# A change to a kernel

A Trainium2 kernel in raw Bass. Each change is traced through the code before it is run; then its result is given, and at the end why.

## The inputs

From the reference program:

~~~python
kernel_name = 'mk_gnn_resnorm_d2_gnn_r8_b2e21c'
~~~

The reference program's inputs, by name, type and shape:

~~~text
x: float32 [12500, 128]
src: int32 [212500]
dst: int32 [212500]
edge_type_8: int32 [212500]
edge_weight: float32 [212500]
L0_gnn_W_msg: float32 [128, 128]
L0_gnn_b_msg: float32 [128]
L0_gnn_W_out: float32 [128, 128]
L0_gnn_b_out: float32 [128]
L1_gnn_w1: float32 [8, 128, 128]
L1_gnn_sl1: float32 [128, 128]
L1_gnn_b1: float32 [128]
L1_gnn_w2: float32 [8, 128, 128]
L1_gnn_sl2: float32 [128, 128]
L1_gnn_b2: float32 [128]
~~~

## The kernel

This version passes the check below. Parts that the changes do not touch are left out, as marked.

~~~python
from contextlib import ExitStack
import concourse.bass as bass
from concourse import mybir
P = 128
F32 = mybir.dt.float32
I32 = mybir.dt.int32
ALU = mybir.AluOpType
ACT = mybir.ActivationFunctionType
AX = mybir.AxisListType.X
UNROLL = 4
TPG = 8
HALF = TPG // 2
GROUP = TPG * P
ROWS = 104
NO_NODE = float(1 << 20)
LN_EPS = 1e-5
class Block:
    def __init__(self, b, first, u):
        self.b = b
        self.n = b + first
        self.u = u % UNROLL
class At:
    def __init__(self, s, u):
        self.s = s
        self.u = u
        self.static = isinstance(s, int)
    def block(self, behind, count, first=0):
        if self.static and not 0 <= self.s + self.u - behind < count:
            return None
        return Block(self.s + (self.u - behind), first, self.u - behind)
    def group(self, q, per_step, count, first=0):
        g = self.s * per_step + (self.u * per_step + q)
        if self.static and not 0 <= g < count:
            return None
        return Block(g, first, self.u * per_step + q)
def pipeline(eng, emit, steps, full):
    lo = -(-(full[0] + UNROLL) // UNROLL)
    hi = max(full[1] // UNROLL, lo)
    for s in range(lo * UNROLL):
        emit(At(s - s % UNROLL, s % UNROLL))
    if hi > lo:
        with eng.Fori(lo, hi) as i:
            for u in range(UNROLL):
                emit(At(i * UNROLL, u))
    for s in range(hi * UNROLL, steps):
        emit(At(s - s % UNROLL, s % UNROLL))
def need(eng, sem, value):
    if isinstance(value, int) and value <= 0:
        return
    eng.wait_ge(sem, value)
def build(nc, x, src, dst, edge_type, edge_weight, W_msg, b_msg, W_out, b_out,
          w1, sl1, b1, w2, sl2, b2, out):
    N, D = x.shape
    E = src.shape[0]
    R = w1.shape[0]
    assert D == P
    BLOCKS = -(-N // P)
    NP = BLOCKS * P
    TAIL = N - (BLOCKS - 1) * P
    GROUPS = -(-(-(-E // GROUP)) // UNROLL) * UNROLL
    EXTRA = -(-BLOCKS // UNROLL) * UNROLL
    SLOTS = -(-(GROUPS + EXTRA) // ROWS) * ROWS
    CHUNKS = SLOTS // ROWS
    assert GROUPS == 2 * ROWS and UNROLL % 2 == 0
    LAG = -(-(GROUPS // 2 * P - N) // P) + 1
    RD = R * D
    H = RD // 2
    ctx = ExitStack()
    with ctx:
        def sb(name, shape, dt=F32):
            return ctx.enter_context(nc.sbuf_tensor(name, shape, dt))
        def sem(name):
            return ctx.enter_context(nc.semaphore(name))
        def ring_sems(name, n):
            return [sem(f"{name}{i}") for i in range(n)]
        msg_table = nc.dram_tensor("msg_table", (NP, D), F32, kind="Internal").ap()
        rel_tables = [nc.dram_tensor(f"rel_table{i}", (NP * R, D), F32, kind="Internal").ap()
                      for i in range(2)]
        x1_dram = nc.dram_tensor("x1_dram", (NP, D), F32, kind="Internal").ap()
        agg = sb("agg", [P, NP + P])
# ... lines 81 to 83 left out
        weight = sb("weight", [P, SLOTS, TPG])
        base_row = sb("base_row", [1, SLOTS], I32)
        unfit_sb = sb("unfit_sb", [1, 1], I32)
        ident = sb("ident", [P, P])
# ... lines 88 to 90 left out
        wm = sb("wm", [P, D])
# ... lines 92 to 98 left out
        rows = sb("rows", [P, UNROLL, TPG, D])
        onehot = sb("onehot", [P, 2, TPG, P])
        xin = sb("xin", [P, UNROLL, D])
# ... lines 102 to 107 left out
        normed = sb("normed", [P, UNROLL, D])
        feat = sb("feat", [P, 2, P])
        tab = sb("tab", [P, UNROLL, RD])
        raw = [sb(f"raw_{a}", [P, GROUP], F32 if a == "weight" else I32)
               for a in ("src", "dst", "type", "weight")]
        flt = [sb(f"flt_{a}", [P, GROUP]) for a in ("src", "rel", "place")]
        low = sb("low", [ROWS, CHUNKS])
        beyond = sb("beyond", [ROWS, 2])
        least = sb("least", [ROWS, 2])
        early = sb("early", [ROWS, 2])
        before = sb("before", [P, P])
        quads = tab[0:ROWS, :, :].rearrange("p u (n f) -> p (u n) f", f=4)
        sorted_dram = nc.dram_tensor("sorted_edges", (SLOTS * GROUP, 4), F32,
                                     kind="Internal").ap()
        member = sb("member", [P, BLOCKS])
# ... lines 123 to 125 left out
        slot = sb("slot", [P, 1], I32)
        slot_f = sb("slot_f", [P, 1])
        quad = sb("quad", [P, 4])
        bank = [ctx.enter_context(nc.psum_tensor(f"bank{i}", [P, 512], F32)) for i in range(8)]
        ps_tab = [bank[0], bank[1]]
        ps_edge = [bank[2], bank[3]]
        ps_a = [bank[4], bank[5]]
        ps_t = [bank[6], bank[7]]
        s_const = sem("s_const")
        s_w = sem("s_w")
        s_raw = ring_sems("s_raw", 4)
        class LayoutSems:
            def __init__(self, name):
                self.clear = sem(f"{name}_clear")
                self.dve = sem(f"{name}_dve")
                self.flt = sem(f"{name}_flt")
                self.tr = sem(f"{name}_tr")
                self.te = sem(f"{name}_te")
                self.low = sem(f"{name}_low")
                self.cnt = sem(f"{name}_cnt")
                self.flag = sem(f"{name}_flag")
        lay, lay2 = LayoutSems("lay"), LayoutSems("lay2")
# ... lines 148 to 158 left out
        class NodeSems:
            def __init__(self, name, ln=False, table=False):
                if ln or not table or name == "msg":
                    self.xin = ring_sems(f"{name}_xin", UNROLL)
                    self.xuse = sem(f"{name}_xuse")
                if ln:
                    self.sums = sem(f"{name}_sums")
                    self.a = sem(f"{name}_a")
                    self.bn = sem(f"{name}_bn")
                    self.mv = sem(f"{name}_mv")
                    self.std = sem(f"{name}_std")
                    self.rstd = sem(f"{name}_rstd")
                    self.norm = sem(f"{name}_norm")
                    self.nst = ring_sems(f"{name}_nst", UNROLL)
                if table:
                    self.t = sem(f"{name}_t")
                    self.feat = sem(f"{name}_feat")
                    self.prod = sem(f"{name}_prod")
                    self.tabd = sem(f"{name}_tabd")
                    self.taba = sem(f"{name}_taba")
                    self.agg = sem(f"{name}_agg")
                    self.tst = ring_sems(f"{name}_tst", UNROLL)
        msg_sems = NodeSems("msg", table=True)
        node_sems = [NodeSems("n0", ln=True, table=True), NodeSems("n1", table=True),
                     NodeSems("n2", ln=True)]
        s_pool_turn = sem("s_pool_turn")
        s_dve_turn = sem("s_dve_turn")
        s_zero = sem("s_zero")
        class EdgeSems:
            def __init__(self, name):
                self.index = sem(f"{name}_index")
                self.rows = [ring_sems(f"{name}_rows{k}", 2) for k in range(UNROLL)]
                self.hot = sem(f"{name}_hot")
                self.scaled = sem(f"{name}_scaled")
                self.relu = sem(f"{name}_relu")
                self.prod = sem(f"{name}_prod")
                self.added = sem(f"{name}_added")
        edge_main, edge_extra = EdgeSems("e"), EdgeSems("x")
        block = ctx.enter_context(nc.Block())
        IN_ORDER = 2
        LOADS = [1, 4]
        BATCHES = 8
        def load_edges(eng, c):
            if c:
                need(eng, lay.flt, c)
                need(eng, lay.tr, BATCHES * c)
                need(eng, lay.clear, c)
            for k, a in enumerate((src, dst, edge_type, edge_weight)):
                left = min(E - c * ROWS * GROUP, ROWS * GROUP)
                full, part = divmod(left, GROUP)
                at, done = c * ROWS * GROUP, 0
                for m in ([full] if full == ROWS else [full // 16 * 16, full % 16]):
                    eng.dma_start(raw[k][done:done + m, :],
                                  a[at:at + m * GROUP].rearrange("(p n) -> p n", p=m)
                                  ).then_inc(s_raw[k], 16)
                    at, done = at + m * GROUP, done + m
                if part:
                    eng.dma_start(raw[k][done:done + 1, 0:part],
                                  a[at:at + part].rearrange("(p n) -> p n", p=1)
                                  ).then_inc(s_raw[k], 16)
        def load_sorted(eng):
            for c in range(CHUNKS):
                need(eng, lay2.tr, BATCHES * c)
                eng.dma_start(quads, sorted_dram[c * ROWS * GROUP:(c + 1) * ROWS * GROUP, :]
                              .rearrange("(p n) f -> p n f", p=ROWS)).then_inc(s_quads, 16)
        def dve_layout(sems, chunks, sorted_edges):
            link = [0]
            def linked(ins):
                ins.then_inc(sems.dve, 1)
                link[0] += 1
                nc.vector.wait_ge(sems.dve, link[0])
            if sorted_edges:
                e_src, e_dst, e_type = (quads[:, :, f] for f in range(3))
            else:
                e_src, e_dst, e_type = (raw[f][0:ROWS, :] for f in range(3))
            f_src, f_rel, f_place = (a[0:ROWS, :] for a in flt)
            for c in range(chunks):
                need(nc.vector, sems.tr, BATCHES * c)
                if sorted_edges:
                    nc.vector.wait_ge(s_quads, 16 * (c + 1))
                else:
                    if c:
                        for k, empty in enumerate((0, int(NO_NODE), 0, 0)):
                            ins = nc.vector.memset(raw[k][96:ROWS, :], empty)
                        linked(ins)
                        nc.vector.sem_inc(sems.clear, 1)
                    for k in range(3):
                        nc.vector.wait_ge(s_raw[k], 16 * LOADS[c])
                linked(nc.vector.tensor_reduce(out=low[:, c:c + 1], in_=e_dst, axis=AX,
                                               op=ALU.min))
                linked(nc.vector.tensor_scalar(low[:, c:c + 1], low[:, c:c + 1], float(N), None,
                                               ALU.min))
                linked(nc.vector.tensor_scalar(f_place, e_dst, low[:, c:c + 1], None,
                                               ALU.subtract))
                if not sorted_edges:
                    linked(nc.vector.tensor_scalar(f_src, f_place, float(P), None, ALU.is_ge))
                    linked(nc.vector.tensor_reduce(out=beyond[:, c:c + 1], in_=f_src, axis=AX,
                                                   op=ALU.add))
                    linked(nc.vector.tensor_tensor(out=early[:, c:c + 1], in0=low[:, c:c + 1],
                                                   in1=least[:, c:c + 1], op=ALU.is_lt))
                nc.vector.tensor_copy(f_src, e_src)
                nc.vector.scalar_tensor_tensor(out=f_rel, in0=e_src, scalar=float(R), in1=e_type,
                                               op0=ALU.mult, op1=ALU.add).then_inc(sems.flt, 1)
            nc.vector.wait_ge(sems.low, 1)
            ins = nc.vector.tensor_copy(base_row[0:1, 0:chunks * ROWS],
                                        bank[0][0:1, 0:chunks * ROWS])
            if not sorted_edges:
                nc.vector.wait_ge(sems.cnt, 1)
                ins = nc.vector.tensor_scalar(unfit_sb[0:1, 0:1], bank[1][0:1, 0:1],
                                              float(E - GROUPS * GROUP), None, ALU.add)
            ins.then_inc(sems.flag, 1)
        def pe_layout(sems, chunks, sorted_edges):
            e_weight = quads[:, :, 3] if sorted_edges else raw[3][0:ROWS, :]
            batch = 0
            for c in range(chunks):
                nc.tensor.wait_ge(sems.flt, c + 1)
                if not sorted_edges:
                    nc.tensor.wait_ge(s_raw[3], 16 * LOADS[c])
                for a in (flt[0][0:ROWS, :], flt[1][0:ROWS, :], flt[2][0:ROWS, :], e_weight):
                    for h in range(2):
                        need(nc.tensor, sems.te, batch - 7)
                        for j in range(HALF):
                            t = h * HALF + j
                            ins = nc.tensor.transpose(bank[batch % 8][:, j * ROWS:(j + 1) * ROWS],
                                                      a[:, t * P:(t + 1) * P],
                                                      ident[0:ROWS, 0:ROWS])
                        ins.then_inc(sems.tr, 1)
                        batch += 1
            need(nc.tensor, sems.te, batch)
            for c in range(chunks):
                ins = nc.tensor.matmul(bank[0][0:1, c * ROWS:(c + 1) * ROWS], low[:, c:c + 1],
                                       ident[0:ROWS, 0:ROWS], start=True, stop=True)
            ins.then_inc(sems.low, 1)
            if not sorted_edges:
                faults = [a[:, c:c + 1] for a in (beyond, early) for c in range(chunks)]
                for i, a in enumerate(faults):
                    ins = nc.tensor.matmul(bank[1][0:1, 0:1], a, ones[0:ROWS, 0:1], start=i == 0,
                                           stop=i == len(faults) - 1)
                ins.then_inc(sems.cnt, 1)
            nc.tensor.wait_ge(sems.flag, 1)
        def act_layout(sems, chunks):
            batch = 0
            for c in range(chunks):
                for a in (msg_index, rel_index, place, weight):
                    for h in range(2):
                        nc.scalar.wait_ge(sems.tr, batch + 1)
                        nc.scalar.activation(
                            a[:, c * ROWS:(c + 1) * ROWS, h * HALF:(h + 1) * HALF],
                            bank[batch % 8][:, 0:HALF * ROWS].rearrange("p (j g) -> p g j",
                                                                        j=HALF),
                            ACT.Copy).then_inc(sems.te, 1)
                        batch += 1
            nc.scalar.wait_ge(sems.te, batch)
        EP = max(d for d in range(1, P + 1) if E % d == 0)
        TILES = E // EP
        PARTS = -(-TILES // GROUP)
        while TILES % PARTS:
            PARTS += 1
        PT = TILES // PARTS
        def sync_sort(eng):
            eng.wait_ge(s_blank, 1)
            for c in range(CHUNKS):
                eng.dma_start(sorted_dram[c * ROWS * GROUP:(c + 1) * ROWS * GROUP, :]
                              .rearrange("(p n) f -> p n f", p=ROWS), quads
                              ).then_inc(s_blanked, 16)
            for n in range(2 * PARTS):
                need(eng, s_partuse, n)
                for k, a in enumerate((src, dst, edge_type, edge_weight)):
                    a = a.rearrange("(p t) -> p t", p=EP)
                    at = (n % PARTS) * PT
                    eng.dma_start(raw[k][0:EP, 0:PT], a[:, at:at + PT]).then_inc(s_part, 16)
            eng.wait_ge(s_dealt, 16 * TILES)
            load_sorted(eng)
            eng.wait_ge(lay2.tr, BATCHES * CHUNKS)
            eng.wait_ge(s_quads, 16 * CHUNKS)
# ... lines 334 to 336 left out
            def linked(ins):
                ins.then_inc(s_link, 1)
                links[0] += 1
                v.wait_ge(s_link, links[0])
# ... lines 341 to 369 left out
                    def then(ins):
                        ins.then_inc(s_link, 1)
                        step[0] += 1
                        v.wait_ge(s_link, t * each + (first + step[0]))
# ... lines 374 to 414 left out
        def pool_sort():
            g = nc.gpsimd
            g.wait_ge(s_blanked, 16 * CHUNKS)
            with g.Fori(0, TILES) as t:
                g.wait_ge(s_quad, t + 1)
                pass_waits(g, s_pool_turn)
                g.indirect_dma_start(sorted_dram,
                                     bass.IndirectOffsetOnAxis(ap=slot[0:EP, :], axis=0),
                                     quad[0:EP, :], None).then_inc(s_dealt, 16)
        def pass_waits(eng, sem):
            eng.sem_inc(sem, 1)
        def rows_in(st):
            return TAIL if isinstance(st.b, int) and st.b == BLOCKS - 1 else P
        def span(st, n=P):
            if isinstance(st.b, int):
                return slice(st.b * P, st.b * P + n)
            return bass.ds(st.b * P, n)
        def loaded(st):
            return (st.n - st.u + UNROLL) * (16 // UNROLL)
        IDX_LEAD = 2
        def group_cols(a, st, lead):
            return a[:, at_index(st.b + lead), :]
        def at_index(b, size=1):
            return slice(b, b + size) if isinstance(b, int) else bass.ds(b, size)
        def gathered(st):
            return (st.n - st.u + UNROLL) * (16 * HALF // UNROLL)
        def act_index(layer, sems, st, lead):
            table_index = msg_index if layer == 0 else rel_index
            for h in range(2):
                need(nc.scalar, sems.rows[st.u][h], gathered(st) - 16 * HALF)
            nc.scalar.activation(index[:, st.u:st.u + 1, :], group_cols(table_index, st, lead),
                                 ACT.Copy).then_inc(sems.index, 1)
        def act_relu(layer, sems, st):
            if layer:
                return
            for h in range(2):
                nc.scalar.wait_ge(sems.scaled, st.n * 2 + (h + 1))
                v = rows[:, st.u, h * HALF:(h + 1) * HALF, :]
                nc.scalar.activation(v, v, ACT.Relu).then_inc(sems.relu, 1)
        def pool_gather(layer, sems, st, lead):
            table = msg_table if layer == 0 else rel_tables[layer - 1]
            nc.gpsimd.wait_ge(sems.index, st.n + 1)
            need(nc.gpsimd, sems.prod, st.n - UNROLL + 1)
            pass_waits(nc.gpsimd, s_pool_turn)
            for t in range(TPG):
                nc.gpsimd.indirect_dma_start(
                    rows[:, st.u, t, :], None, table,
                    bass.IndirectOffsetOnAxis(ap=index[:, st.u, t:t + 1], axis=0)
                ).then_inc(sems.rows[st.u][t // HALF], 16)
# ... lines 464 to 482 left out
        def dve_add(sems, st, lead):
            k = st.u % 2
            base = nc.vector.value_load(base_row[0:1, at_index(st.b + lead)], min_val=0,
                                        max_val=N)
            nc.vector.wait_ge(sems.prod, st.n + 1)
            need(nc.vector, sems.added, st.n)
            window = agg[:, bass.ds(base, P)]
            nc.vector.tensor_tensor(out=window, in0=window, in1=ps_edge[k][:, 0:P],
                                    op=ALU.add).then_inc(sems.added, 1)
        def pe_group(layer, sems, st):
# ... lines 493 to 495 left out
            for h in range(2):
                if layer == 0:
                    nc.tensor.wait_ge(sems.relu, st.n * 2 + (h + 1))
                else:
                    nc.tensor.wait_ge(sems.rows[st.u][h], gathered(st))
                for j in range(HALF):
                    t = h * HALF + j
                    ins = nc.tensor.matmul(ps_edge[k][:, 0:P], rows[:, st.u, t, :],
                                           onehot[:, k, t, :], start=t == 0, stop=t == TPG - 1)
            ins.then_inc(sems.prod, 1)
        def edge_step(eng, layer, sems, at, per_step, groups, lead, first):
            for q in range(per_step):
                st = at.group(q, per_step, groups, first)
                if eng is nc.scalar:
                    if at.static and at.s + at.u == 0 and q == 0:
                        for g in range(IDX_LEAD):
                            act_index(layer, sems, Block(g, first, g), lead)
                    ahead = at.group(q + IDX_LEAD, per_step, groups, first)
                    if ahead is not None:
                        act_index(layer, sems, ahead, lead)
                    if st is not None:
                        act_relu(layer, sems, st)
                elif eng is nc.vector:
                    if st is not None:
                        dve_group(layer, sems, st, lead)
                    last = at.group(q - 1, per_step, groups, first)
                    if last is not None:
                        dve_add(sems, last, lead)
                elif st is not None:
                    if eng is nc.gpsimd:
                        pool_gather(layer, sems, st, lead)
                    elif eng is nc.tensor:
                        pe_group(layer, sems, st)
        def edge_loop(eng, layer, sems, groups, lead, first):
            pipeline(eng, lambda at: edge_step(eng, layer, sems, at, 1, groups, lead, first),
                     groups + (eng is nc.vector), (1, groups - IDX_LEAD))
        QUAD = UNROLL
        QUADS = -(-BLOCKS // QUAD)
        quad_in = tab[:, :, 0:QUAD * D]
        quad_out = tab[:, :, QUAD * D:2 * QUAD * D]
        quad_feat = rows[:, 0:2, 0:QUAD, :].rearrange("p k u n -> p k (u n)")
        def blocks_in(st):
            if isinstance(st.b, int) and st.b == QUADS - 1:
                return BLOCKS - (QUADS - 1) * QUAD, TAIL
            return QUAD, P
        def quad_copies(eng, st, slot, dram, padded, load, semaphore):
            count, last = blocks_in(st)
            whole = count if padded or last == P else count - 1
            start = st.b * (QUAD * P)
            pieces = [(0, whole, P)] + ([(whole, 1, last)] if whole < count else [])
            for u, m, r in pieces:
                side = slot[0:r, st.u, u * D:(u + m) * D].rearrange("p (u d) -> p u d", d=D)
                far = dram[at_index(start + u * P, m * r), :].rearrange("(u p) d -> p u d", p=r)
                a, b = (side, far) if load else (far, side)
                eng.dma_start(a, b).then_inc(semaphore, 16)
        def message_table(eng):
            s = msg_sems
            def emit(at):
                if eng is nc.sync:
                    st = at.block(0, QUADS)
                    if st is not None:
                        need(eng, s.xuse, st.n - UNROLL + 1)
                        quad_copies(eng, st, quad_in, x, False, True, s.xin[st.u])
                    st = at.block(3, QUADS)
                    if st is not None:
                        eng.wait_ge(s.tabd, st.n + 1)
                        quad_copies(eng, st, quad_out, msg_table, True, False, s.tst[st.u])
                if eng is nc.tensor:
                    st = at.block(0, QUADS)
                    if st is not None:
                        short = isinstance(st.b, int) and st.b == QUADS - 1 and TAIL < P
                        eng.wait_ge(s.xin[st.u], loaded(st) + (16 if short else 0))
                        need(eng, s.feat, st.n - 1)
                        count, last = blocks_in(st)
                        for u in range(count):
                            r = last if u == count - 1 else P
                            ins = eng.transpose(ps_t[st.u % 2][:, u * P:u * P + r],
                                                quad_in[0:r, st.u, u * D:(u + 1) * D],
                                                ident[0:r, 0:r])
                        ins.then_inc(s.xuse, 1)
                    st = at.block(1, QUADS)
                    if st is not None:
                        eng.wait_ge(s.feat, st.n + 1)
                        need(eng, s.tabd, st.n - 1)
                        count, last = blocks_in(st)
                        for u in range(count):
                            r = last if u == count - 1 else P
                            ins = eng.matmul(ps_a[st.u % 2][0:r, u * D:(u + 1) * D],
                                             quad_feat[:, st.u % 2, u * P:u * P + r],
                                             wm[:, :], start=True, stop=True)
                        ins.then_inc(s.prod, 1)
                if eng is nc.scalar:
                    st = at.block(0, QUADS)
                    if st is not None:
                        count, last = blocks_in(st)
                        w = (count - 1) * P + last
                        eng.wait_ge(s.xuse, st.n + 1)
                        need(eng, s.prod, st.n - 1)
                        eng.activation(quad_feat[:, st.u % 2, 0:w], ps_t[st.u % 2][:, 0:w],
                                       ACT.Copy).then_inc(s.feat, 1)
                if eng is nc.vector:
                    st = at.block(0, QUADS)
                    if st is not None:
                        count, last = blocks_in(st)
                        eng.wait_ge(s.prod, st.n + 1)
                        need(eng, s.tst[st.u], loaded(st) - 16)
                        for a, b, r in [(0, count, P)] if last == P else \
                                [(0, count - 1, P), (count - 1, count, last)]:
                            ins = eng.tensor_copy(quad_out[0:r, st.u, a * D:b * D],
                                                  ps_a[st.u % 2][0:r, a * D:b * D])
                        ins.then_inc(s.tabd, 1)
            deepest = {nc.sync: 3, nc.tensor: 1, nc.scalar: 0, nc.vector: 0}[eng]
            pipeline(eng, emit, QUADS + deepest, (deepest, QUADS - 1))
        PRODUCTS = (3, 0)
        LAST_STAGE = (4, 1, 2)
        LOAD_AHEAD = 2
        def act_nodes(layer, stage):
            sems = node_sems[layer]
            st = stage(PRODUCTS[layer] + 1) if layer < 2 else None
            if st is not None:
                k = st.u % 2
                nc.scalar.wait_ge(sems.prod, st.n + 1)
                need(nc.scalar, sems.tst[st.u], loaded(st) - 16)
                nc.scalar.activation(tab[:, st.u, H:RD], ps_tab[1][:, :], ACT.Copy
                                     ).then_inc(sems.taba, 1)
                nc.scalar.activation(agg[:, span(st)], ps_t[k][:, P:2 * P], ACT.Identity,
                                     bias=br[layer][:, :]).then_inc(sems.agg, 1)
            st = stage(0)
            if st is not None:
                k = st.u % 2
                if layer == 1:
                    need(nc.scalar, sems.prod, st.n - 1)
                    nc.scalar.activation(feat[:, k, :], agg[:, span(st)], ACT.Relu
                                         ).then_inc(sems.feat, 1)
                else:
                    need(nc.scalar, sems.a, st.n - 1)
# ... lines 632 to 635 left out
            if st is not None:
# ... lines 637 to 639 left out
                nc.scalar.activation(feat[:, k, :], ps_t[k][:, 0:P], ACT.Copy
                                     ).then_inc(sems.feat, 1)
            st = stage(1)
            if st is not None and layer != 1:
# ... lines 644 to 715 left out
        def sync_nodes(layer, stage):
# ... lines 717 to 724 left out
            if st is not None:
                nc.sync.wait_ge(sems.tabd, st.n + 1)
                nc.sync.wait_ge(sems.taba, st.n + 1)
                table = rel_tables[layer].rearrange("(n r) d -> n (r d)", r=R)
                nc.sync.dma_start(table[span(st), :], tab[:, st.u, :]).then_inc(sems.tst[st.u], 16)
            st = stage(2) if layer != 1 else None
            if st is not None:
                nc.sync.wait_ge(sems.norm, st.n + 1)
                r = P if layer == 0 else rows_in(st)
                to = x1_dram if layer == 0 else out
                nc.sync.dma_start(to[span(st, r), :], normed[0:r, st.u, :]
                                  ).then_inc(sems.nst[st.u], 16)
        def node_step(eng, layer, at, lag):
            run = {nc.scalar: act_nodes, nc.tensor: pe_nodes, nc.vector: dve_nodes,
                   nc.sync: sync_nodes}.get(eng)
            if run is not None:
                run(layer, lambda j: at.block(lag + j, BLOCKS))
        def node_loop(eng, layer):
            last = LOAD_AHEAD + LAST_STAGE[layer]
            pipeline(eng, lambda at: node_step(eng, layer, at, LOAD_AHEAD), BLOCKS + last,
                     (last, BLOCKS - 1))
        def fused_loop(eng, layer):
            def emit(at):
                edge_step(eng, layer, edge_main, at, 2, GROUPS, 0, layer * GROUPS)
                if eng is nc.scalar:
                    st = at.block(LAG, BLOCKS)
                    if st is not None:
                        done = at.s * 2 + (at.u * 2 + 1)
                        if at.static:
                            done = min(done, GROUPS)
                        eng.wait_ge(edge_main.added, done + layer * GROUPS)
                node_step(eng, layer, at, LAG)
            last = LAG + LAST_STAGE[layer]
# ... lines 758 to 761 left out
            else:
                pipeline(eng, emit, BLOCKS + last, (last, (GROUPS - IDX_LEAD) // 2))
        def all_stored(eng, ring, blocks=BLOCKS):
            for u in range(UNROLL):
                eng.wait_ge(ring[u], 16 * len(range(u, blocks, UNROLL)))
        def tables_ready(eng, layer):
            all_stored(eng, *((msg_sems.tst, QUADS) if layer == 0
                              else (node_sems[layer - 1].tst,)))
        def layers(eng, unfit):
            def before_edges(layer):
                if eng is nc.gpsimd:
                    tables_ready(eng, layer)
                if eng is nc.vector and layer:
                    eng.wait_ge(node_sems[layer - 1].agg, BLOCKS)
            def before_nodes(layer):
                if eng is nc.sync and layer == 2:
                    all_stored(eng, node_sems[0].nst)
            with eng.If(unfit == 0):
                for layer in range(3):
                    before_edges(layer)
                    before_nodes(layer)
                    fused_loop(eng, layer)
            with eng.If(unfit != 0):
                for layer in range(3):
                    before_edges(layer)
                    if eng is not nc.sync:
                        edge_loop(eng, layer, edge_main, GROUPS, 0, layer * GROUPS)
                        eng.wait_ge(edge_main.added, (layer + 1) * GROUPS)
                        edge_loop(eng, layer, edge_extra, EXTRA, GROUPS, layer * EXTRA)
                        eng.wait_ge(edge_extra.added, (layer + 1) * EXTRA)
                    before_nodes(layer)
                    if eng is not nc.gpsimd:
                        node_loop(eng, layer)
        def window_check(eng):
            eng.wait_ge(lay.flag, 1)
            return eng.value_load(unfit_sb[0:1, 0:1], min_val=0, max_val=GROUPS * GROUP)
        weights = (
# ... lines 799 to 804 left out
        WEIGHTS = 16 * len(weights)
        @block.sync
        def _(eng):
            load_edges(eng, 0)
            load_edges(eng, 1)
            unfit = window_check(eng)
            with eng.If(unfit != 0):
                sync_sort(eng)
            message_table(eng)
            layers(eng, unfit)
            for ring in (node_sems[0].tst, node_sems[0].nst, node_sems[1].tst, node_sems[2].nst):
                all_stored(eng, ring)
        @block.gpsimd
        def _(eng):
            eng.iota(columns[:, :], [[1, P]], base=0, channel_multiplier=0,
                     allow_small_or_imprecise_dtypes=True)
            eng.iota(least[:, :], [[ROWS * P // 2, IN_ORDER]], base=P // 2 - LAG * P,
                     channel_multiplier=P // 2, allow_small_or_imprecise_dtypes=True)
            eng.memset(ones[:, :], 1.0)
            eng.memset(eps[:, :], LN_EPS)
            eng.memset(ident[:, :], 0.0).then_inc(s_const, 1)
            eng.wait_ge(s_const, 1)
            eng.affine_select(out=ident[:, :], in_=ident[:, :], compare_op=ALU.not_equal,
                              fill=1.0, base=0, pattern=[[-1, P]], channel_multiplier=1)
            eng.affine_select(out=before[:, :], in_=ones[:, :], compare_op=ALU.is_ge,
                              fill=0.0, base=-1, pattern=[[1, P]], channel_multiplier=-1
                              ).then_inc(s_const, 1)
            unfit = window_check(eng)
            with eng.If(unfit != 0):
                pool_sort()
            layers(eng, unfit)
        @block.vector
        def _(eng):
            eng.memset(agg[:, :], 0.0).then_inc(s_zero, 1)
            eng.wait_ge(s_const, 2)
            dve_layout(lay, IN_ORDER, False)
            unfit = window_check(eng)
            with eng.If(unfit != 0):
                dve_sort()
                dve_layout(lay2, CHUNKS, True)
                eng.wait_ge(lay2.te, BATCHES * CHUNKS)
                eng.wait_ge(lay2.flag, 1)
            message_table(eng)
            eng.wait_ge(s_zero, 1)
            eng.wait_ge(lay.te, BATCHES * IN_ORDER)
            eng.wait_ge(s_w, WEIGHTS)
            layers(eng, unfit)
        @block.tensor
        def _(eng):
            eng.wait_ge(s_const, 2)
            pe_layout(lay, IN_ORDER, False)
            unfit = window_check(eng)
            with eng.If(unfit != 0):
                pe_sort()
                pe_layout(lay2, CHUNKS, True)
            eng.wait_ge(s_w, WEIGHTS)
            message_table(eng)
            layers(eng, unfit)
        @block.scalar
        def _(eng):
            for to, a in weights:
                eng.dma_start(to, a).then_inc(s_w, 16)
            act_layout(lay, IN_ORDER)
            unfit = window_check(eng)
            with eng.If(unfit != 0):
                act_layout(lay2, CHUNKS)
            message_table(eng)
            eng.wait_ge(s_w, WEIGHTS)
            layers(eng, unfit)
_INS = ['x', 'src', 'dst', 'edge_type_8', 'edge_weight', 'L0_gnn_W_msg', 'L0_gnn_b_msg',
        'L0_gnn_W_out', 'L0_gnn_b_out', 'L1_gnn_w1', 'L1_gnn_sl1', 'L1_gnn_b1', 'L1_gnn_w2',
        'L1_gnn_sl2', 'L1_gnn_b2']
def kernel(**inputs):
# ... lines 878 to 883 left out
    for name in _INS:
        a = _np.ascontiguousarray(inputs[name])
        arrays[f"in_{name}_dram"] = a
        args.append(nc.dram_tensor(f"in_{name}_dram", a.shape, _mybir.dt.from_np(a.dtype),
                                   kind="ExternalInput").ap())
    args.append(nc.dram_tensor("out_0_dram", inputs["x"].shape, _mybir.dt.float32,
# ... lines 890 to 894 left out
~~~

## The check

Each version is built for the chip and then run in the instruction-level simulator with its race detector on. The run must end, and the outputs must be finite and agree with the reference within bounds. A version can fail by a data race, a semaphore race, a deadlock, NaN or inf, wrong values, a read of memory that it has not written, or a refusal by the build. The simulator fills memory that was never written with NaN and refuses most reads of bytes that still belong to an earlier tile.

## Change 1, to the kernel above

~~~diff
--- before.py
+++ after.py
@@ -108,15 +108,16 @@
         normed = sb("normed", [P, UNROLL, D])
         feat = sb("feat", [P, 2, P])
         tab = sb("tab", [P, UNROLL, RD])
-        raw = [sb(f"raw_{a}", [P, GROUP], F32 if a == "weight" else I32)
-               for a in ("src", "dst", "type", "weight")]
+        raws = [[sb(f"raw{c}_{a}", [P, GROUP], F32 if a == "weight" else I32)
+                 for a in ("src", "dst", "type", "weight")] for c in range(2)]
+        raw = raws[0]
         flt = [sb(f"flt_{a}", [P, GROUP]) for a in ("src", "rel", "place")]
         low = sb("low", [ROWS, CHUNKS])
         beyond = sb("beyond", [ROWS, 2])
         least = sb("least", [ROWS, 2])
         early = sb("early", [ROWS, 2])
         before = sb("before", [P, P])
-        quads = tab[0:ROWS, :, :].rearrange("p u (n f) -> p (u n) f", f=4)
+        quads = rows[0:ROWS, :, :, :].rearrange("p u t (n f) -> p (u t n) f", f=4)
         sorted_dram = nc.dram_tensor("sorted_edges", (SLOTS * GROUP, 4), F32,
                                      kind="Internal").ap()
         member = sb("member", [P, BLOCKS])
@@ -181,6 +182,7 @@
         msg_sems = NodeSems("msg", table=True)
         node_sems = [NodeSems("n0", ln=True, table=True), NodeSems("n1", table=True),
                      NodeSems("n2", ln=True)]
+        s_cut = sem("s_cut")
         s_pool_turn = sem("s_pool_turn")
         s_dve_turn = sem("s_dve_turn")
         s_zero = sem("s_zero")
@@ -200,20 +202,18 @@
         BATCHES = 8
         def load_edges(eng, c):
             if c:
-                need(eng, lay.flt, c)
-                need(eng, lay.tr, BATCHES * c)
-                need(eng, lay.clear, c)
+                eng.wait_ge(lay.clear, 1)
             for k, a in enumerate((src, dst, edge_type, edge_weight)):
                 left = min(E - c * ROWS * GROUP, ROWS * GROUP)
                 full, part = divmod(left, GROUP)
                 at, done = c * ROWS * GROUP, 0
                 for m in ([full] if full == ROWS else [full // 16 * 16, full % 16]):
-                    eng.dma_start(raw[k][done:done + m, :],
+                    eng.dma_start(raws[c][k][done:done + m, :],
                                   a[at:at + m * GROUP].rearrange("(p n) -> p n", p=m)
                                   ).then_inc(s_raw[k], 16)
                     at, done = at + m * GROUP, done + m
                 if part:
-                    eng.dma_start(raw[k][done:done + 1, 0:part],
+                    eng.dma_start(raws[c][k][done:done + 1, 0:part],
                                   a[at:at + part].rearrange("(p n) -> p n", p=1)
                                   ).then_inc(s_raw[k], 16)
         def load_sorted(eng):
@@ -227,21 +227,18 @@
                 ins.then_inc(sems.dve, 1)
                 link[0] += 1
                 nc.vector.wait_ge(sems.dve, link[0])
-            if sorted_edges:
-                e_src, e_dst, e_type = (quads[:, :, f] for f in range(3))
-            else:
-                e_src, e_dst, e_type = (raw[f][0:ROWS, :] for f in range(3))
+            if not sorted_edges:
+                for k, empty in enumerate((0, int(NO_NODE), 0, 0)):
+                    ins = nc.vector.memset(raws[1][k][96:ROWS, :], empty)
+                ins.then_inc(sems.clear, 1)
             f_src, f_rel, f_place = (a[0:ROWS, :] for a in flt)
             for c in range(chunks):
                 need(nc.vector, sems.tr, BATCHES * c)
                 if sorted_edges:
+                    e_src, e_dst, e_type = (quads[:, :, f] for f in range(3))
                     nc.vector.wait_ge(s_quads, 16 * (c + 1))
                 else:
-                    if c:
-                        for k, empty in enumerate((0, int(NO_NODE), 0, 0)):
-                            ins = nc.vector.memset(raw[k][96:ROWS, :], empty)
-                        linked(ins)
-                        nc.vector.sem_inc(sems.clear, 1)
+                    e_src, e_dst, e_type = (raws[c][f][0:ROWS, :] for f in range(3))
                     for k in range(3):
                         nc.vector.wait_ge(s_raw[k], 16 * LOADS[c])
                 linked(nc.vector.tensor_reduce(out=low[:, c:c + 1], in_=e_dst, axis=AX,
@@ -268,9 +265,9 @@
                                               float(E - GROUPS * GROUP), None, ALU.add)
             ins.then_inc(sems.flag, 1)
         def pe_layout(sems, chunks, sorted_edges):
-            e_weight = quads[:, :, 3] if sorted_edges else raw[3][0:ROWS, :]
             batch = 0
             for c in range(chunks):
+                e_weight = quads[:, :, 3] if sorted_edges else raws[c][3][0:ROWS, :]
                 nc.tensor.wait_ge(sems.flt, c + 1)
                 if not sorted_edges:
                     nc.tensor.wait_ge(s_raw[3], 16 * LOADS[c])
@@ -529,83 +526,77 @@
         def edge_loop(eng, layer, sems, groups, lead, first):
             pipeline(eng, lambda at: edge_step(eng, layer, sems, at, 1, groups, lead, first),
                      groups + (eng is nc.vector), (1, groups - IDX_LEAD))
-        QUAD = UNROLL
-        QUADS = -(-BLOCKS // QUAD)
-        quad_in = tab[:, :, 0:QUAD * D]
-        quad_out = tab[:, :, QUAD * D:2 * QUAD * D]
-        quad_feat = rows[:, 0:2, 0:QUAD, :].rearrange("p k u n -> p k (u n)")
-        def blocks_in(st):
-            if isinstance(st.b, int) and st.b == QUADS - 1:
-                return BLOCKS - (QUADS - 1) * QUAD, TAIL
-            return QUAD, P
-        def quad_copies(eng, st, slot, dram, padded, load, semaphore):
-            count, last = blocks_in(st)
-            whole = count if padded or last == P else count - 1
-            start = st.b * (QUAD * P)
-            pieces = [(0, whole, P)] + ([(whole, 1, last)] if whole < count else [])
-            for u, m, r in pieces:
-                side = slot[0:r, st.u, u * D:(u + m) * D].rearrange("p (u d) -> p u d", d=D)
-                far = dram[at_index(start + u * P, m * r), :].rearrange("(u p) d -> p u d", p=r)
-                a, b = (side, far) if load else (far, side)
-                eng.dma_start(a, b).then_inc(semaphore, 16)
+        QUAD = 4
+        SHEET = QUAD * P
+        SHEETS = -(-N // SHEET)
+        CUT = (N - (SHEETS - 1) * SHEET) // QUAD
+        assert N % QUAD == 0
+        sheet_in = tab[:, :, 0:QUAD * D]
+        sheet_out = tab[:, :, QUAD * D:2 * QUAD * D]
+        sheet_feat = rows[:, 0:2, 0:QUAD, :].rearrange("p k u n -> p k (u n)")
+        def parts(st):
+            return CUT if isinstance(st.b, int) and st.b == SHEETS - 1 else P
+        def move_sheet(eng, st, slot, dram, load, semaphores):
+            r = parts(st)
+            runs = [(0, r)] if r % 16 == 0 else [(0, r // 16 * 16), (r // 16 * 16, r)]
+            for n, (p0, p1) in enumerate(runs):
+                if p0 == p1:
+                    continue
+                far = dram[at_index(st.b * SHEET + p0 * QUAD, (p1 - p0) * QUAD), :].rearrange(
+                    "(p u) d -> p (u d)", u=QUAD)
+                side = slot[p0:p1, st.u, :]
+                to, of = (side, far) if load else (far, side)
+                eng.dma_start(to, of).then_inc(semaphores[st.u] if n == 0 else s_cut, 16)
+        def load_sheet(eng, st):
+            need(eng, msg_sems.xuse, st.n - UNROLL + 1)
+            move_sheet(eng, st, sheet_in, x, True, msg_sems.xin)
         def message_table(eng):
             s = msg_sems
             def emit(at):
-                if eng is nc.sync:
-                    st = at.block(0, QUADS)
-                    if st is not None:
-                        need(eng, s.xuse, st.n - UNROLL + 1)
-                        quad_copies(eng, st, quad_in, x, False, True, s.xin[st.u])
-                    st = at.block(3, QUADS)
-                    if st is not None:
-                        eng.wait_ge(s.tabd, st.n + 1)
-                        quad_copies(eng, st, quad_out, msg_table, True, False, s.tst[st.u])
-                if eng is nc.tensor:
-                    st = at.block(0, QUADS)
-                    if st is not None:
-                        short = isinstance(st.b, int) and st.b == QUADS - 1 and TAIL < P
-                        eng.wait_ge(s.xin[st.u], loaded(st) + (16 if short else 0))
-                        need(eng, s.feat, st.n - 1)
-                        count, last = blocks_in(st)
-                        for u in range(count):
-                            r = last if u == count - 1 else P
-                            ins = eng.transpose(ps_t[st.u % 2][:, u * P:u * P + r],
-                                                quad_in[0:r, st.u, u * D:(u + 1) * D],
-                                                ident[0:r, 0:r])
-                        ins.then_inc(s.xuse, 1)
-                    st = at.block(1, QUADS)
-                    if st is not None:
-                        eng.wait_ge(s.feat, st.n + 1)
-                        need(eng, s.tabd, st.n - 1)
-                        count, last = blocks_in(st)
-                        for u in range(count):
-                            r = last if u == count - 1 else P
-                            ins = eng.matmul(ps_a[st.u % 2][0:r, u * D:(u + 1) * D],
-                                             quad_feat[:, st.u % 2, u * P:u * P + r],
-                                             wm[:, :], start=True, stop=True)
-                        ins.then_inc(s.prod, 1)
-                if eng is nc.scalar:
-                    st = at.block(0, QUADS)
-                    if st is not None:
-                        count, last = blocks_in(st)
-                        w = (count - 1) * P + last
-                        eng.wait_ge(s.xuse, st.n + 1)
-                        need(eng, s.prod, st.n - 1)
-                        eng.activation(quad_feat[:, st.u % 2, 0:w], ps_t[st.u % 2][:, 0:w],
-                                       ACT.Copy).then_inc(s.feat, 1)
-                if eng is nc.vector:
-                    st = at.block(0, QUADS)
-                    if st is not None:
-                        count, last = blocks_in(st)
-                        eng.wait_ge(s.prod, st.n + 1)
-                        need(eng, s.tst[st.u], loaded(st) - 16)
-                        for a, b, r in [(0, count, P)] if last == P else \
-                                [(0, count - 1, P), (count - 1, count, last)]:
-                            ins = eng.tensor_copy(quad_out[0:r, st.u, a * D:b * D],
-                                                  ps_a[st.u % 2][0:r, a * D:b * D])
-                        ins.then_inc(s.tabd, 1)
-            deepest = {nc.sync: 3, nc.tensor: 1, nc.scalar: 0, nc.vector: 0}[eng]
-            pipeline(eng, emit, QUADS + deepest, (deepest, QUADS - 1))
+                st = at.block(0, SHEETS)
+                if eng is nc.sync and st is not None:
+                    eng.wait_ge(s.tabd, st.n + 1)
+                    move_sheet(eng, st, sheet_out, msg_table, False, s.tst)
+                    ahead = at.block(-UNROLL, SHEETS)
+                    if ahead is not None:
+                        load_sheet(eng, ahead)
+                if eng is nc.tensor and st is not None:
+                    r = parts(st)
+                    eng.wait_ge(s.xin[st.u], loaded(st))
+                    if r % 16:
+                        eng.wait_ge(s_cut, 16)
+                    need(eng, s.feat, st.n - 1)
+                    for u in range(QUAD):
+                        ins = eng.transpose(ps_t[st.u % 2][:, u * P:u * P + r],
+                                            sheet_in[0:r, st.u, u * D:(u + 1) * D],
+                                            ident[0:r, 0:r])
+                    ins.then_inc(s.xuse, 1)
+                if eng is nc.scalar and st is not None:
+                    eng.wait_ge(s.xuse, st.n + 1)
+                    need(eng, s.prod, st.n - 1)
+                    w = slice(0, parts(st))
+                    to, of = (a.rearrange("p (u n) -> p u n", u=QUAD)[:, :, w]
+                              for a in (sheet_feat[:, st.u % 2, :], ps_t[st.u % 2][:, :]))
+                    eng.activation(to, of, ACT.Copy).then_inc(s.feat, 1)
+                if eng is nc.vector and st is not None:
+                    r = parts(st)
+                    eng.wait_ge(s.prod, st.n + 1)
+                    need(eng, s.tst[st.u], loaded(st) - 16)
+                    eng.tensor_copy(sheet_out[0:r, st.u, :], ps_a[st.u % 2][0:r, :]
+                                    ).then_inc(s.tabd, 1)
+                st = at.block(1, SHEETS)
+                if eng is nc.tensor and st is not None:
+                    r = parts(st)
+                    eng.wait_ge(s.feat, st.n + 1)
+                    need(eng, s.tabd, st.n - 1)
+                    for u in range(QUAD):
+                        ins = eng.matmul(ps_a[st.u % 2][0:r, u * D:(u + 1) * D],
+                                         sheet_feat[:, st.u % 2, u * P:u * P + r], wm[:, :],
+                                         start=True, stop=True)
+                    ins.then_inc(s.prod, 1)
+            late = 1 if eng is nc.tensor else 0
+            early = UNROLL if eng is nc.sync else 0
+            pipeline(eng, emit, SHEETS + late, (late, SHEETS - 1 - early))
         PRODUCTS = (3, 0)
         LAST_STAGE = (4, 1, 2)
         LOAD_AHEAD = 2
@@ -765,8 +756,11 @@
             for u in range(UNROLL):
                 eng.wait_ge(ring[u], 16 * len(range(u, blocks, UNROLL)))
         def tables_ready(eng, layer):
-            all_stored(eng, *((msg_sems.tst, QUADS) if layer == 0
-                              else (node_sems[layer - 1].tst,)))
+            if layer == 0:
+                all_stored(eng, msg_sems.tst, SHEETS)
+                need(eng, s_cut, 32 if CUT % 16 else 0)
+            else:
+                all_stored(eng, node_sems[layer - 1].tst)
         def layers(eng, unfit):
             def before_edges(layer):
                 if eng is nc.gpsimd:
@@ -807,6 +801,8 @@
         def _(eng):
             load_edges(eng, 0)
             load_edges(eng, 1)
+            for b in range(UNROLL):
+                load_sheet(eng, Block(b, 0, b))
             unfit = window_check(eng)
             with eng.If(unfit != 0):
                 sync_sort(eng)
@@ -829,13 +825,13 @@
             eng.affine_select(out=before[:, :], in_=ones[:, :], compare_op=ALU.is_ge,
                               fill=0.0, base=-1, pattern=[[1, P]], channel_multiplier=-1
                               ).then_inc(s_const, 1)
+            eng.memset(agg[:, :], 0.0).then_inc(s_zero, 1)
             unfit = window_check(eng)
             with eng.If(unfit != 0):
                 pool_sort()
             layers(eng, unfit)
         @block.vector
         def _(eng):
-            eng.memset(agg[:, :], 0.0).then_inc(s_zero, 1)
             eng.wait_ge(s_const, 2)
             dve_layout(lay, IN_ORDER, False)
             unfit = window_check(eng)
~~~

### Trace

1. The diff, hunk by hunk.
   - `raws`: two sets of four [128, 1024] buffers, with `raw = raws[0]`. `quads` moves from `tab` to `rows`.
   - `s_cut`: a new semaphore.
   - `load_edges`: three waits become `eng.wait_ge(lay.clear, 1)`, and the destinations become `raws[c]`.
   - `dve_layout`: the memsets of rows 96 to 103 move to the front and act on `raws[1]`, followed by one `sems.clear` increment.
   - `pe_layout`: `e_weight` is taken per chunk.
   - Message table: blocks become sheets of 512 nodes, four nodes to a partition. Loads run four sheets ahead.
   - `tables_ready`: waits `SHEETS` and `s_cut`.
   - Sync block: four `load_sheet` calls come before the window check.
   - `agg` memset: moves from the vector block to the gpsimd block.

2. Extra space: four buffers of 4096 bytes per partition, so 16 KiB. Many shapes are left out, so no total can be formed. The printed large buffers (`agg` at 49.5 KiB, `rows` at 16 KiB, `raw` at 16 KiB, `flt` at 12 KiB, `onehot` at 8 KiB, and `tab` at 16 KiB if RD is 1024, which `ps_tab[1][:, :]` of 512 filling `H:RD` implies) do not by themselves reach the limit.

3. `quads` in `rows`: the row holds 4*8*128 = 4096 floats, which is 1024 quads, equal to GROUP. Could `sheet_feat` overwrite quads still in use? ACT writes it after `act_layout(lay2, CHUNKS)`. That needs `lay2.tr` up to 8*CHUNKS, and PE transposes only after `flt`, which follows the vector reads. On the unfit path this order closes the question. The body of `dve_sort` is left out, so its use of the buffers cannot be checked.

4. Memsets: the four vector memsets write `raws[1][k][96:104]`, and the last one raises `clear` to 1. Sync then loads chunk 1, which may overwrite those rows. The memset and the load are ordered by `clear`. Vector work completes in order on its queue, and the old code likewise marked only the last memset. Rows 0 to 95 must come from the loads. With LOADS[1] = 4, chunk 1 makes three DMAs per array, which fits `[96, full % 16]` plus a part.

5. The waits removed from `load_edges(eng, 1)` are `lay.flt >= 1` and `lay.tr >= 8`, and `clear` is now raised earlier. They protected the bytes of `raw`, and the second buffer set replaces that. They also did a second job: `lay.flt` reached 1 only after the vector engine had passed `wait_ge(s_raw[k], 16 * LOADS[0])`, and `lay.tr` reached 8 only after PE had passed its own wait of 16 on `s_raw[3]`. Does anything now keep chunk 1's increments off `s_raw` until those waits pass?

6. Run it by hand. Sync issues chunk 0: for each k, one DMA of 104 rows (`full == ROWS`), `.then_inc(s_raw[k], 16)`. Vector waits `s_const` 2, runs four memsets and raises `clear` to 1. None of this depends on a load. Sync passes `wait_ge(lay.clear, 1)` and issues chunk 1's three DMAs per array, each adding 16 to the same `s_raw[k]`. Vector then waits `s_raw[k] >= 16` and reads `raws[0][k]`. The final value is 64, but 16 may be made of any mix of the four DMAs' increments.

7. Can the single sync queue close this? The Trainium skill's DMA page says completion is not FIFO per issuing engine. Each participating SDMA engine posts its own +1, and the issuing sequencer writes the remaining 16 - k at once. By the divisor rule 104 partitions give k = 13, so chunk 0 contributes 3 immediately. Chunk 1's 96-row DMA has k = 16, so its engines 13 to 15 carry none of chunk 0's data. Its small tail and part DMAs use few engines, so most of their 16 arrives at once. For instance the one-row part of `[1, part]` can itself supply many increments early, depending on how it is split. The value 16 can therefore be met while chunk 0 is still landing. The same page warns of exactly two in-flight DMAs on one semaphore.

8. The waits affected are `s_raw[0..2] >= 16` on vector and `s_raw[3] >= 16` on PE. PE first waits `flt >= 1`, but that tells nothing about the weight array's DMA. The chunk-1 wait of 64 is the full sum and is sound. A passed chunk-0 wait thus no longer proves that `raws[0]` has landed, so a data race on those bytes follows from the same cause.

9. Is `s_cut` similar? The cut load adds 16 and PE waits 16. The cut store adds the second 16 only after `tabd` for that sheet, which follows PE's wait through `prod`. The total of 32 is awaited in `tables_ready`. No mix is possible, so `s_cut` is sound. `xin[u]` is also safe: the next load of a slot waits `xuse >= n - 3`, after PE consumed the earlier one.

10. Look-ahead: `at.block(-UNROLL, SHEETS)` gives sheet s+u+4. In the Fori the highest trip is at most SHEETS-6, so ahead is at most SHEETS-2, which is a full sheet. The last, cut sheet is handled statically. Preloaded sheets 0 to 3 let PE start, and each later load waits on an `xuse` already reachable, so no cycle shows.

11. Layout of a sheet: partition p, column u holds node 4p+u. The transpose, matmul and store keep u, and `(p u) d -> p (u d)` writes back to the same row. The ACT copy limits columns to `parts(st)` in each of four pieces, matching the matmul's `u * P:u * P + r`. Values hold, and no unwritten column is read.

12. `agg` on gpsimd: `s_zero` rises after the memset, and vector waits `s_zero` before `layers`. The other engines touch `agg` after `added`. An SBUF memset is legal there. Node-phase writes to `tab` follow gathers that wait for the sheets' stores, `s_cut` included.

13. Weighing: the sheet rewrite traces clean on the printed lines. The certain structural fault is the shared `s_raw[k]`, with a wait of 16 that four unordered DMAs can meet on the ordinary path at the very start. The expected report is a semaphore race on `s_raw`. A data race on `raws[0]` is the next likeliest form, and a pass would need the simulator to treat the queue's completions as ordered.

Verdict before the run: it fails with a semaphore race (chance of passing: 14 in 100).

### Result

The version failed with a semaphore race.

~~~text
SemaphoreRace: SP (I-57) increments semaphore 102:s_raw0 from 16 to 32 and is not ordered after DVE (I-5362)'s wait for it >= 16, which can be met by SP (I-52) (incremented it to 16) and also by this update: on hardware the wait may pass after either.
~~~

## Trying a fix

Steps 5 to 7 found it. In the message, DVE I-5362 is the chunk 0 wait for 16; SP I-52 is chunk 0's src load; SP I-57 is a chunk 1 load taking s_raw0 from 16 to 32. Each chunk needs its own semaphores.

~~~diff
--- before.py
+++ after.py
@@ -135,5 +135,5 @@
         s_const = sem("s_const")
         s_w = sem("s_w")
-        s_raw = ring_sems("s_raw", 4)
+        s_raw = ring_sems("s_raw", 8)
         class LayoutSems:
             def __init__(self, name):
@@ -199,5 +199,5 @@
         block = ctx.enter_context(nc.Block())
         IN_ORDER = 2
-        LOADS = [1, 4]
+        LOADS = [1, 3]
         BATCHES = 8
         def load_edges(eng, c):
@@ -211,10 +211,10 @@
                     eng.dma_start(raws[c][k][done:done + m, :],
                                   a[at:at + m * GROUP].rearrange("(p n) -> p n", p=m)
-                                  ).then_inc(s_raw[k], 16)
+                                  ).then_inc(s_raw[4 * c + k], 16)
                     at, done = at + m * GROUP, done + m
                 if part:
                     eng.dma_start(raws[c][k][done:done + 1, 0:part],
                                   a[at:at + part].rearrange("(p n) -> p n", p=1)
-                                  ).then_inc(s_raw[k], 16)
+                                  ).then_inc(s_raw[4 * c + k], 16)
         def load_sorted(eng):
             for c in range(CHUNKS):
@@ -241,5 +241,5 @@
                     e_src, e_dst, e_type = (raws[c][f][0:ROWS, :] for f in range(3))
                     for k in range(3):
-                        nc.vector.wait_ge(s_raw[k], 16 * LOADS[c])
+                        nc.vector.wait_ge(s_raw[4 * c + k], 16 * LOADS[c])
                 linked(nc.vector.tensor_reduce(out=low[:, c:c + 1], in_=e_dst, axis=AX,
                                                op=ALU.min))
@@ -271,5 +271,5 @@
                 nc.tensor.wait_ge(sems.flt, c + 1)
                 if not sorted_edges:
-                    nc.tensor.wait_ge(s_raw[3], 16 * LOADS[c])
+                    nc.tensor.wait_ge(s_raw[4 * c + 3], 16 * LOADS[c])
                 for a in (flt[0][0:ROWS, :], flt[1][0:ROWS, :], flt[2][0:ROWS, :], e_weight):
                     for h in range(2):
~~~

Chunk 0 now ends at 16 and chunk 1 at 48 on separate semaphores, each wait asking for its full sum, so no foreign increment can meet it. The early load stays. Four more semaphores must fit among the 256 on the core, of which some are reserved, and 48 rests on three chunk 1 loads per array, as the old total of 64 implies. A fault behind the first, likely in the sheets or left-out sort lines, remains the main risk. Chance of passing: 82 in 100.

The patched version passed the check.

The run confirms that the patched version passes, race detector included; it was not run on a chip. The five hunks were tested only together. The patch cures the fault: chunk 1's increments leave the semaphores on which 16 is awaited. It gives up nothing of the change but takes four more semaphores. Restoring the waits on `lay.flt` and `lay.tr` in `load_edges` would also order the loads, but would give up the early start.

## Why change 1 failed

For a wait for at least a count that proves DMA increments, as here, an increment that it did not count is safe only if ordered after the wait or after the increments that it counted. This rule is settled from the tools' source. Before the change, `need(eng, lay.flt, c)` and `need(eng, lay.tr, BATCHES * c)` gave the first order.

A chip could be harmed too: step 7's partial increments could let DVE read `raws[0]` before it has landed.

The trace in hindsight. The verdict was right. Step 5 decided it by listing the second job of the removed waits, and step 6 ran the order through to the shared `s_raw[k]`. Steps 5 and 6 hold on recount, and so does step 7's 16 - 13 = 3.

The patched version's pass shows neither the semaphore race nor the data race of step 8. It also agrees, for the simulator, with steps 2, 9, 10 and 11, whose lines the patch leaves as they were. Step 3 rested partly on the omitted `dve_sort`, and step 12's claim on `agg` partly on omitted node code.

To carry over. When a load is double-buffered and its waits on the earlier consumer are dropped, check whether those waits also kept the next load's increments off a semaphore on which a smaller value is still awaited; if they did, give the second buffer its own semaphore, or order those increments after that wait or after the increments that it counts.
